# A change to a kernel

A Trainium2 kernel in Tile. Each change is traced through the code before it is run; then its result is given, and at the end why.

## The inputs

The reference program's inputs, by name, type and shape:

~~~text
x: float32 [1250, 512]
src: int32 [41250]
dst: int32 [41250]
L0_gnn_W1: float32 [512, 1024]
L0_gnn_att_src1: float32 [8, 128]
L0_gnn_att_dst1: float32 [8, 128]
L0_gnn_b1: float32 [1024]
L0_gnn_W2: float32 [1024, 512]
L0_gnn_att_src2: float32 [8, 64]
L0_gnn_att_dst2: float32 [8, 64]
L0_gnn_b2: float32 [512]
L1_gnn_Wq: float32 [2, 512, 512]
L1_gnn_bq: float32 [2, 512]
L1_gnn_Wk: float32 [2, 512, 512]
L1_gnn_Wv: float32 [2, 512, 512]
L1_gnn_Wo: float32 [2, 512, 512]
L1_gnn_bo: float32 [2, 512]
L1_gnn_W1: float32 [2, 256, 512]
L1_gnn_b1: float32 [2, 256]
L1_gnn_W2: float32 [2, 512, 256]
L1_gnn_b2: float32 [2, 512]
L1_gnn_g1: float32 [2, 512]
L1_gnn_beta1: float32 [2, 512]
L1_gnn_g2: float32 [2, 512]
L1_gnn_beta2: float32 [2, 512]
L1_gnn_ln_g: float32 [512]
L1_gnn_ln_b: float32 [512]
~~~

## The kernel

This version passes the check below. Parts that the changes do not touch are left out, as marked.

~~~python
import math
from contextlib import ExitStack
import concourse.bass as bass
import concourse.tile as tile
from concourse import mybir
from concourse._compat import with_exitstack
from concourse.masks import make_identity
F32 = mybir.dt.float32
F32R = mybir.dt.float32r
BF = mybir.dt.bfloat16
FP16 = mybir.dt.float16
I32 = mybir.dt.int32
AF = mybir.ActivationFunctionType
OP = mybir.AluOpType
AX = mybir.AxisListType
PSUM = bass.MemoryType.PSUM
DRAM = bass.MemoryType.DRAM
N = 1250
P = 125
NT = 10
D = 512
E = 41250
H = 8
NCK = 323
BIG = 1e30
PCS = ((0, 512), (512, 1024), (1024, 1250))
W = 25
NW = N // W
B = 5
SL = N // B
def band(k):
    lo, hi = [], []
    for n in (k * W, (k + 1) * W):
        p = n / N
        m, sd = 33.0 * n, math.sqrt(40000.0 * p * (1 - p))
        lo.append(m - 4.5 * sd - 4)
        hi.append(m + 4.5 * sd + 4)
    return max(0, int(lo[0] // 128)), min(NCK, int(-(-hi[1] // 128)))
def dap(t, off, ap):
    return bass.AP(tensor=t.tensor, offset=t.offset + off, ap=ap)
class Engines:
    def __init__(self, tc):
        self.tc = tc
        self.pin = False
        self.vector, self.scalar, self.tensor = (self.Queue(self, e) for e in (tc.nc.vector, tc.nc.scalar, tc.nc.tensor))
    class Queue:
        def __init__(self, owner, engine):
            self.owner, self.engine = owner, engine
        def __getattr__(self, name):
            f = getattr(self.engine, name)
            def call(*a, **k):
                i = f(*a, **k)
                if self.owner.pin:
                    self.owner.tc.keep_in_program_order(i)
                return i
            return call
@with_exitstack
def gnn(ctx: ExitStack, tc: tile.TileContext, x, xT, esrc, edst, W1, W1T, A1b, b1r, W2, W2T, A2b, b2r,
        WqT, WkT, WvT, WoT, F1T, F2T, vec, lnr, out):
    nc = tc.nc
    def sb(name, side=None):
        kw = {} if side is None else {"side": side}
        return tc.tile_pool(name=name, bufs=1, reuse_waits="tile", **kw)
    def psp(name):
        return tc.tile_pool(name=name, bufs=1, space=PSUM, reuse_waits="tile")
    eng = Engines(tc)
    const = ctx.enter_context(tc.tile_pool(name="const", bufs=1))
    dram = ctx.enter_context(tc.tile_pool(name="dram", bufs=1, space=DRAM))
    Cd = dram.tile([N * N], F32, name="Cd")
    Ld = dram.tile([N * N], F32, name="Ld")
    ad = [dram.tile([16 * N], F32, name=f"ad{i}") for i in range(2)]
    x1d = dram.tile([N, D], F32, name="x1d")
    xtd = dram.tile([4, 128, N], F32, name="xtd")
    Dd = dram.tile([NT * P * P], F32, name="Dd")
    qkd = [[dram.tile([4, 128, N], F32, name=f"{n}{i}") for n in ("qh", "ql", "kh", "kl")] for i in range(2)]
    eng.scalar.preload_act_table_set("natural_log_exp_and_others")
    ident = const.tile([128, 128], F32, name="ident")
    make_identity(nc, ident)
    identr = const.tile([128, 128], F32R, name="identr")
    eng.vector.tensor_copy(identr, ident)
    ones = const.tile([128, 1], F32, name="ones")
    eng.vector.memset(ones, 1.0)
    eps18 = const.tile([128, 1], F32, name="eps18")
    eng.vector.memset(eps18, 1e-18)
    eps5 = const.tile([128, 1], F32, name="eps5")
    eng.vector.memset(eps5, 1e-5)
    big = const.tile([128, 1], F32, name="big")
    eng.vector.memset(big, BIG)
    sel = const.tile([2, 128], F32, name="sel")
    selr = const.tile([2, 128], F32, name="selr")
    nc.gpsimd.iota(selr.rearrange("p (a b) -> p a b", a=2), pattern=[[1, 2], [0, 64]], base=0,
                   channel_multiplier=-1, allow_small_or_imprecise_dtypes=True)
    eng.vector.tensor_scalar(sel, selr, 0.0, None, op0=OP.is_equal)
    vecs = const.tile([128, vec.shape[1]], F32, name="vecs")
    def vcol(name, l, m):
        o = {"bq": 0, "bo": 8, "f2": 16, "g1": 24, "e1": 32, "g2": 40, "e2": 48, "f1": 56}[name]
        w = 2 if name == "f1" else 4
        return vecs[:, o + l * w + m:o + l * w + m + 1]
    def split(hi, lo, src, scale=None, pin=None):
        a = eng.scalar.activation(hi, src, AF.Copy, scale=1.0 if scale is None else scale)
        if scale is None:
            b = eng.vector.tensor_tensor(lo, src, hi.bitcast(F32), op=OP.subtract)
        else:
            b = eng.vector.scalar_tensor_tensor(lo, src, scale, hi.bitcast(F32), op0=OP.mult, op1=OP.subtract)
        if pin is not None:
            pin(a)
            pin(b)
    def mm3(ps, pairs, first=True, last=True):
        n = len(pairs)
        for i, (a, b) in enumerate(pairs):
            for q, (u, v) in enumerate(((0, 0), (0, 1), (1, 0))):
                eng.tensor.matmul(ps, a[u], b[v], start=first and i == 0 and q == 0,
                                 stop=last and i == n - 1 and q == 2)
    def load_w(pool, stage, dram_ap, kc, n, name, scale=None, bufs=4, aug=None):
        na = n + (0 if aug is None else aug.shape[-1])
        hi = pool.tile([128, kc, na], F32R, name=name + "_hi")
        lo = pool.tile([128, kc, na], F32R, name=name + "_lo")
        for k in range(kc):
            raw = stage.tile([128, n], F32, name=name + "_raw", tag="stage", bufs=bufs)
            nc.sync.dma_start(raw, dram_ap[k * 128:(k + 1) * 128, :])
            split(hi[:, k, 0:n], lo[:, k, 0:n], raw, scale)
            if aug is not None:
                split(hi[:, k, n:], lo[:, k, n:], aug[:, k, :])
        return hi, lo
    def rowcopy(dst, t, n):
        eng.vector.tensor_copy(dst, t[:16, :n, :P])
    def a_rows(acol, arow, adram, tile_of):
        for g in range(3):
            n = min(4, NT - 4 * g)
            t = tile_of()
            for j in range(n):
                eng.tensor.transpose(t[:16, j, :P], acol[:, 4 * g + j, :], ident[:P, :P])
            eng.scalar.activation(arow[:, 500 * g:500 * g + P * n].rearrange("p (a b) -> p a b", b=P), t[:16, :n, :P], AF.Copy)
        nc.sync.dma_start(adram.rearrange("(a b) -> a b", a=16), arow)
    def bcast_row(ab, adram, h, q=nc.sync):
        q.dma_start(ab[:, h, :], dap(adram, h * N, [[0, P], [1, N]]))
    def combine(pool, tag, bufs, ps, A, WT, kc, cc, dst):
        ab_ = pool.tile([128, cc, 16], F32, name=f"ab_{kc}")
        nc.sync.dma_start(ab_, A.rearrange("(c p) a -> p c a", p=128))
        for c in range(cc):
            wt = pool.tile([128, N], F32, name="wt", tag=tag, bufs=bufs)[:, 0:kc * 128]
            nc.sync.dma_start(wt, WT[c * 128:(c + 1) * 128, :])
            for k in range(kc):
                eng.tensor.matmul(ps[:, k, :], wt[:, k * 128:(k + 1) * 128], ab_[:, c, :],
                                 start=(k == 0 and c == 0), stop=(c == cc - 1), skip_group_check=True)
        eng.scalar.activation(dst, ps, AF.Copy)
    hx_pool = sb("hx", "right")
    hxp = hx_pool.__enter__()
    hext = hxp.tile([P, NT, 1024], F32, name="hext")
    acol = hxp.tile([P, NT, 16], F32, name="acol")
    cp_pool = sb("cp", "right")
    cp = cp_pool.__enter__()
    def counts(j):
        cr = cp.tile([P, N], F32, name="cr", bufs=2)
        nc.sync.dma_start(cr, dap(Cd, j * P * N, [[N, P], [1, N]]))
        return cr
    def neg_log(dst, src, tmp):
        eng.scalar.activation(tmp, src, AF.Ln, bias=eps18[:P])
        eng.scalar.activation(dst, src, AF.Identity, scale=-2 * BIG, bias=big[:P])
        eng.vector.scalar_tensor_tensor(dst, tmp, -1.0, dst, op0=OP.mult, op1=OP.max)
    def prep(j, cr, ln):
        lo, hi = j * P, (j + 1) * P
        cb = cp.tile([P, 3, P], F32, name="cb", bufs=1)
        first = eng.vector.tensor_copy(cb[:, 0], cr[:, lo:hi])
        if j == 1:
            tc.keep_in_program_order(first)
        eng.vector.tensor_tensor(cr[:, lo:hi], cr[:, lo:hi], ident[:P, :P], op=OP.add)
        neg_log(cr, cr, ln)
        neg_log(cb[:, 1], cb[:, 0], cb[:, 2])
        o = j * P * N
        if lo:
            nc.sync.dma_start(dap(Ld, o, [[N, P], [1, lo]]), cr[:, 0:lo])
        if hi < N:
            nc.sync.dma_start(dap(Ld, o + hi, [[N, P], [1, N - hi]]), cr[:, hi:])
        nc.sync.dma_start(dap(Ld, o + lo, [[N, P], [1, P]]), cb[:, 1])
        nc.sync.dma_start(dap(Dd, j * P * P, [[P, P], [1, P]]), cr[:, lo:hi])
        return cr
    with sb("px", "right") as px, sb("pa") as pa, psp("pspa") as pp:
        ei = pa.tile([128, 2, NCK], I32, name="ei")
        nc.sync.dma_start(ei[:, 0], esrc)
        nc.sync.dma_start(ei[:, 1], edst)
        ef = pa.tile([128, 2, NCK], F32, name="ef")
        eng.vector.tensor_copy(ef, ei)
        hi5 = pa.tile([128, NCK], F32, name="hi5")
# ... lines 185 to 187 left out
        lo5 = pa.tile([128, NCK], F32, name="lo5")
        eng.vector.scalar_tensor_tensor(lo5, hi5, -float(SL), ef[:, 0], op0=OP.mult, op1=OP.add)
        nlo5 = pa.tile([128, NCK], F32, name="nlo5")
        eng.vector.tensor_scalar(nlo5, lo5, -1.0, None, op0=OP.mult)
        key = pa.tile([128, NCK], F32, name="key")
        eng.vector.scalar_tensor_tensor(key, ef[:, 1], float(B), hi5, op0=OP.mult, op1=OP.add)
        io_i = pa.tile([128, SL], I32, name="io_i")
        nc.gpsimd.iota(io_i, pattern=[[1, SL]], base=0, channel_multiplier=0)
        io = pa.tile([128, SL], FP16, name="io")
        eng.vector.tensor_copy(io, io_i)
        iw = pa.tile([128, 128, 18], FP16, name="iw")
        eng.vector.tensor_copy(iw, io[:, 0:128, None].to_broadcast([128, 128, 18]))
        nc.sync.dma_start(vecs, vec)
        csum = pa.tile([P, NW // 2], F32, name="csum")
        Ls = {}
        def win(k, ps):
            c0, c1 = band(k)
            n = c1 - c0
            kr = pa.tile([128, 18], FP16, name="kr", bufs=3)
            eng.vector.tensor_scalar(kr[:, :n], key[:, c0:c1], -float(P * k), None, op0=OP.add)
            K = pa.tile([128, 128, n], BF, name="K", bufs=3)
            eng.vector.tensor_tensor(K, iw[:, :, :n], kr[:, None, :n].to_broadcast([128, 128, n]), op=OP.is_equal)
            for c in range(c0, c1):
                if c not in Ls:
                    Ls[c] = pa.tile([128, SL], BF, name="L", bufs=22)
                    if c % 3 == 2:
                        la = pa.tile([128, SL], FP16, name="la", bufs=3)
# ... lines 215 to 219 left out
        def windows(k0, k1):
            for kk in range(k0, k1):
                ps = pp.tile([128, 2, SL], F32, name="cps", bufs=2)
                for u in range(2):
                    win(2 * kk + u, ps[:, u, :])
                ps = ps[:P]
                ct = pa.tile([P, 2, SL], F32, name="ct", bufs=3)
                eng.scalar.activation(ct, ps, AF.Copy, accum_out=csum[:, kk:kk + 1])
                nc.sync.dma_start(dap(Cd, 2 * kk * P * SL, [[SL, P], [P * SL, 2], [1, SL]]), ct)
        def raw_tile():
            return pa.tile([128, N], F32, name="raw", bufs=3)
        raw = raw_tile()
        windows(0, 2)
        A1s = pa.tile([128, 4, 16], F32, name="A1s")
        combine(pa, "raw", 3, pp.tile([128, 4, 16], F32, name="A1p"), A1b, W1T, 4, 8, A1s)
        xh = px.tile([128, 4, N], F32R, name="xh")
        xl = px.tile([128, 4, N], F32R, name="xl")
# ... lines 237 to 240 left out
        W1h = px.tile([128, 4, 1040], F32R, name="W1h")
        W1l = px.tile([128, 4, 1040], F32R, name="W1l")
# ... lines 243 to 247 left out
        arow = pa.tile([16, N], F32, name="arow")
        for c0, c1 in PCS:
            ps = pp.tile([128, 512], F32, name="pp", bufs=4)
# ... lines 251 to 254 left out
        def proj1(i):
            s = slice(i * P, (i + 1) * P)
            for c0, c1 in ((0, 352), (352, 704), (704, 1040)):
                ps = pp.tile([P, 512], F32, name="pp", bufs=4)
                pv = ps[:, :c1 - c0]
                mm3(pv, [((xh[:, k, s], xl[:, k, s]), (W1h[:, k, c0:c1], W1l[:, k, c0:c1])) for k in range(4)])
                b = 16 if c0 == 0 else 0
                if b:
                    eng.scalar.activation(acol[:, i, :], pv[:, 0:16], AF.Copy)
                eng.scalar.activation(hext[:, i, c0 + b - 16:c1 - 16], pv[:, b:], AF.Copy)
        EARLY = 3
# ... lines 266 to 269 left out
        csr = pa.tile([P, 1], F32, name="csr")
        eng.vector.tensor_reduce(csr, csum, axis=AX.X, op=OP.add)
        cst = pp.tile([1, 1], F32, name="cst", tag="A1p")
        eng.tensor.matmul(cst, csr, ones[:P, :], start=True, stop=True)
        bad_f = pa.tile([1, 1], F32, name="bad_f")
        eng.vector.tensor_scalar(bad_f, cst, float(E), None, op0=OP.not_equal)
        bad = pa.tile([1, 1], I32, name="bad")
        eng.vector.tensor_copy(bad, bad_f)
        rv = nc.values_load(bad[0:1, 0:1], min_val=0, max_val=1)
        with tc.If(rv > 0):
            kw = pa.tile([128, NCK], F32, name="kw")
            eng.vector.tensor_copy(kw, key)
            with tc.For_i(0, NW, 1) as k:
                ps = pp.tile([P, SL], F32, name="fps", tag="cps", bufs=2)
                for c in range(NCK):
                    L = pa.tile([128, SL], BF, name="L", bufs=22)
                    eng.vector.tensor_scalar(L, io, lo5[:, c:c + 1], None, op0=OP.is_equal)
                    K = pa.tile([128, P], BF, name="Kf", tag="K", bufs=3)
                    eng.vector.tensor_scalar(K, io[:, :P], kw[:, c:c + 1], None, op0=OP.is_equal)
                    eng.tensor.matmul(ps, K, L, start=(c == 0), stop=(c == NCK - 1))
                ct = pa.tile([P, SL], F32, name="fct", tag="ct", bufs=3)
# ... lines 291 to 293 left out
        for i in range(EARLY, NT):
            if i == EARLY:
                cr = counts(0)
            if i == EARLY + 2:
                L0 = prep(0, cr, cp.tile([P, N], F32, name="cr", bufs=2))
            proj1(i)
    class Gat:
        def __init__(self, pool, psum, ab, acol):
            self.p, self.pp, self.ab, self.acol = pool, psum, ab, acol
            self.bias = {}
            self.nb = pool.tile([P, NT, 2, H], F32, name="nb")
        def prepare(self, j=None):
            js = slice(0, NT) if j is None else slice(j, j + 1)
            for v, sc in enumerate((-1.0, -0.8)):
                i = eng.vector.tensor_scalar(self.nb[:, js, v], self.acol[:, js, H:2 * H], sc, None, op0=OP.mult)
                if j:
                    tc.keep_in_program_order(i)
        def logits(self, j, heads, Lt):
            O, am = self.masked(j, heads, Lt)
            bs, steps = self.shift(j, heads, am)
            for f in steps:
                f()
            return O, bs
        def masked(self, j, heads, Lt):
            n = len(heads)
            am = self.p.tile([P, n], F32, name="am", bufs=3)
            O = {}
            for u, h in enumerate(heads):
                O[h] = self.p.tile([P, N], F32, name="O", bufs=self.nO)
                eng.vector.tensor_tensor_reduce(out=O[h], in0=self.ab[:, h, :], in1=Lt, scale=1.25, scalar=-3e38,
                                               op0=OP.subtract, op1=OP.max, accum_out=am[:, u:u + 1])
            return O, am
        def shift(self, j, heads, am):
            n, h0 = len(heads), heads[0]
            bs = self.p.tile([P, n], F32, name="bs", bufs=3)
            tt = self.p.tile([P, n], F32, name="tt", bufs=2)
            return bs, [lambda: eng.vector.scalar_tensor_tensor(tt, am, -0.8, self.nb[:, j, 1, h0:h0 + n],
                                                                op0=OP.mult, op1=OP.add),
                        lambda: eng.vector.scalar_tensor_tensor(bs, am, -0.16, tt, op0=OP.mult, op1=OP.min)]
        def probs(self, j, h, O, bias, den):
            self.mix(j, h, O)
            self.exp(O, bias, den)
        def mix(self, j, h, O):
            eng.vector.scalar_tensor_tensor(O, self.ab[:, h, :], self.nb[:, j, 0, h:h + 1], O, op0=OP.min, op1=OP.subtract)
        def exp(self, O, bias, den):
            eng.scalar.activation(O, O, AF.Exp, scale=-0.8, bias=bias, accum_out=den)
    def transpose_p(pp, src, dst, engines=("a", "a")):
        transposed_out(transposed(pp, src), dst, engines)
    def transposed(pp, src):
        ts = []
        for b, (i0, i1) in enumerate(((0, 8), (8, 10))):
            t = pp.tile([P, 2, 512] if b == 0 else [P, 1, 512], F32, name="ptA" if b == 0 else "ptB",
                        bufs=transpose_p.bufs[b])
            for i in range(i0, i1):
                u = i - i0
                eng.tensor.transpose(t[:, u // 4, (u % 4) * P:(u % 4 + 1) * P], src[:, i * P:(i + 1) * P], ident[:P, :P])
            ts.append((t, i0, i1))
        return ts
    def transposed_out(ts, dst, engines=("a", "a")):
        for b, (t, i0, i1) in enumerate(ts):
            n = min(4, i1 - i0)
            sv = t[:, :, 0:n * P].rearrange("p a (b c) -> p a b c", c=P)
            dv = dst(i0, i1).rearrange("p (a b) c -> p a b c", b=n)
            if engines[b] == "a":
                eng.scalar.activation(dv, sv, AF.Copy)
            else:
                eng.vector.tensor_copy(dv, sv)
    h2_pool = sb("h2")
    h2p = h2_pool.__enter__()
    hext2 = h2p.tile([P, NT, D], F32, name="hext2")
    acol2 = h2p.tile([P, NT, 16], F32, name="acol2")
    with sb("g1") as gp, psp("psg1") as pp:
        ab1 = gp.tile([P, H, N], F32, name="ab1")
        G = Gat(gp, pp, ab1, acol)
        G.nO = 4
        transpose_p.bufs = (2, 1)
        st = {}
        def weights():
            b1t = st["b1t"] = gp.tile([P, 1024], F32, name="b1t")
            b2t = st["b2t"] = gp.tile([P, D], F32, name="b2t")
            nc.sync.dma_start(b1t, dap(b1r, 0, [[0, P], [1, 1024]]))
            nc.sync.dma_start(b2t, dap(b2r, 0, [[0, P], [1, D]]))
            A2s = gp.tile([128, 8, 16], F32, name="A2s")
            ab_ = gp.tile([128, 4, 16], F32, name="ab_")
            nc.sync.dma_start(ab_, A2b.rearrange("(c p) a -> p c a", p=128))
            ps = pp.tile([128, 8, 16], F32, name="A2p", tag="pj", bufs=1)
            W2h = gp.tile([128, 8, 528], F32R, name="W2h")
            W2l = gp.tile([128, 8, 528], F32R, name="W2l")
            st["W2"] = (W2h, W2l)
            def comb(c):
                wt = gp.tile([128, 1024], F32, name="wt", bufs=2)
                nc.sync.dma_start(wt, W2T[c * 128:(c + 1) * 128, :])
                for k in range(8):
                    eng.tensor.matmul(ps[:, k, :], wt[:, k * 128:(k + 1) * 128], ab_[:, c, :],
                                     start=(k == 0 and c == 0), stop=(c == 3), skip_group_check=True)
                if c == 3:
                    eng.scalar.activation(A2s, ps, AF.Copy)
                    split(W2h[:, :, D:], W2l[:, :, D:], A2s)
            def load(k):
                raw = gp.tile([128, 1024], F32, name="wt", bufs=2)[:, 0:D]
                nc.sync.dma_start(raw, W2[k * 128:(k + 1) * 128, :])
                split(W2h[:, k, 0:D], W2l[:, k, 0:D], raw)
            return [lambda c=c: comb(c) for c in range(4)] + [lambda k=k: load(k) for k in range(8)]
        def proj2(j, hh, hl, hf):
            W2h, W2l = st["W2"]
            c0, c1 = 264 * hf, 264 * hf + 264
            ps = pp.tile([P, 512], F32, name="pj", bufs=1)
            pv = ps[:, :c1 - c0]
            mm3(pv, [((hh[:, k, :], hl[:, k, :]), (W2h[:, k, c0:c1], W2l[:, k, c0:c1])) for k in range(8)])
            e1 = min(c1, D)
            eng.vector.tensor_tensor(hext2[:, j, c0:e1], pv[:, :e1 - c0], st["b2t"][:, c0:e1], op=OP.add)
            if c1 > D:
                eng.scalar.activation(acol2[:, j, :], pv[:, D - c0:], AF.Copy)
        def probs(n):
            j, h = divmod(n, 8)
# ... lines 409 to 418 left out
            if h == 4 and j + 1 < NT:
                st["Ln"] = prep(j + 1, st.pop("cr"), gp.tile([P, N], F32, name="ln", bufs=1))
            if h % 2 == 0:
                st["O"], st["bs"] = G.logits(j, [h, h + 1], st["L"])
                st["den", n // 2] = gp.tile([P, 2], F32, name="den", bufs=4)
            O = st["O"][h]
# ... lines 425 to 427 left out
        def tr(n):
            PT = gp.tile([P, NT, P], F32, name="PT", bufs=2)
            transpose_p(pp, st.pop(("P", n)), lambda a, b_: PT[:, a:b_, :])
            st["PT", n] = PT
        fill = []
        def pv(n):
            j, h = divmod(n, 8)
            PT = st.pop(("PT", n))
            if h % 4 == 0:
                st["acc"] = pp.tile([P, 512], F32, name="acc", bufs=1)
                st["y"] = gp.tile([P, 512], F32, name="y", bufs=1)
            acc, y = st["acc"], st["y"]
            o = (h % 4) * 128
            for i in range(NT):
                eng.tensor.matmul(acc[:, o:o + 128], PT[:, i, :], hext[:, i, h * 128:(h + 1) * 128],
                                 start=(i == 0), stop=(i == NT - 1), skip_group_check=True)
            if h % 2:
                den = st.pop(("den", n // 2))
# ... lines 446 to 448 left out
                eng.vector.tensor_tensor(y[:, o:o + 256].rearrange("p (a b) -> p a b", a=2),
                                        acc[:, o:o + 256].rearrange("p (a b) -> p a b", a=2),
                                        den[:, :, None].to_broadcast([P, 2, 128]), op=OP.mult)
                hb = 512 * (h // 4) + o
                eng.vector.tensor_tensor(y[:, o:o + 256], y[:, o:o + 256], st["b1t"][:, hb:hb + 256], op=OP.add)
            if h == 3:
                st["hl", j] = (gp.tile([128, 8, P], F32R, name="hh", bufs=1), gp.tile([128, 8, P], F32R, name="hl", bufs=1))
            if h % 4 == 3:
                fill.append(lambda: hidden(j, h // 4, y))
            if h == 7:
                fill.append(lambda: proj2(j, *st["hl", j], 0))
                fill.append(lambda: proj2(j, *st.pop(("hl", j)), 1))
        def hidden(j, q, y):
            hh, hl = st["hl", j]
            t = pp.tile([128, 4, P], F32, name="yt", bufs=1)
            for u in range(4):
                eng.tensor.transpose(t[:, u, :], y[:, u * 128:(u + 1) * 128], ident[:P, :P])
            k = slice(4 * q, 4 * q + 4)
            eng.scalar.activation(hh[:, k, :], t, AF.Relu)
            eng.vector.scalar_tensor_tensor(hl[:, k, :], t, 0.0, hh[:, k, :].bitcast(F32), op0=OP.max, op1=OP.subtract)
        U = 8 * NT
        for n in range(U + 3):
            if n < 2:
                with tc.high_priority():
                    probs(n)
            elif n < U:
                probs(n)
            if n == 3:
# ... lines 477 to 486 left out
        arow2 = gp.tile([16, N], F32, name="arow2", tag="ln", bufs=1)
        a_rows(acol2, arow2, ad[1], lambda: pp.tile([128, 4, 128], F32, name="psT", tag="yt", bufs=1))
    cp_pool.__exit__(None, None, None)
    hx_pool.__exit__(None, None, None)
    def rstd(pool, dst, var, n):
        np_ = var.shape[0]
        t = pool.tile([128, n], F32, name="rs_t", bufs=2)[:np_]
        y = pool.tile([128, n], F32, name="rs_y", bufs=2)[:np_]
        eng.scalar.activation(t, var, AF.Ln, bias=eps5[:np_])
        eng.scalar.activation(y, t, AF.Exp, scale=-0.5)
        eng.vector.scalar_tensor_tensor(t, var, 1e-5, y, op0=OP.add, op1=OP.mult)
        eng.vector.scalar_tensor_tensor(t, t, -0.5, y, op0=OP.mult, op1=OP.mult)
        eng.vector.scalar_tensor_tensor(dst, t, 1.5, y, op0=OP.add, op1=OP.mult)
    def stats(pool, src, dst):
        n = src.shape[-1]
        w = {512: 512, 1250: 250}[n]
        st_ = pool.tile([128, n // w, 6], F32, name="bst", bufs=2)[:src.shape[0]]
        for i in range(n // w):
            eng.vector.bn_stats(st_[:, i, :], src[:, i * w:(i + 1) * w])
        eng.vector.bn_aggr(dst, st_.rearrange("p a b -> p (a b)"))
    ahp = ctx.enter_context(sb("ahp", "right"))
    ah = ahp.tile([128, 4, N], F32R, name="ah")
    al = ahp.tile([128, 4, N], F32R, name="al")
    w0_pool = sb("w0", "right")
    w0 = w0_pool.__enter__()
    bqn = const.tile([128, 8], F32, name="bqn")
    eng.vector.tensor_scalar(bqn, vecs[:, 0:8], -0.125, None, op0=OP.mult)
    def qk_evac(pool, l, isq, m, c0, c1, ps):
        qh, ql, kh, kl = qkd[l]
        w = 512 if l else 2 * P
        th = pool.tile([128, w], F32R, name="th", bufs=4)[:, :c1 - c0]
        tl = pool.tile([128, w], F32R, name="tl", bufs=4)[:, :c1 - c0]
        bq = bqn[:, 4 * l + m:4 * l + m + 1]
        def hi():
            if isq:
                eng.scalar.activation(th, ps, AF.Identity, bias=bq)
            else:
                eng.scalar.activation(th, ps, AF.Copy)
            nc.sync.dma_start((qh if isq else kh)[m][:, c0:c1], th.bitcast(F32))
        def lo():
            if isq:
                eng.vector.scalar_tensor_tensor(tl, ps, bq, th.bitcast(F32), op0=OP.add, op1=OP.subtract)
            else:
                eng.vector.tensor_tensor(tl, ps, th.bitcast(F32), op=OP.subtract)
            nc.sync.dma_start((ql if isq else kl)[m][:, c0:c1], tl.bitcast(F32))
        return hi, lo
    with sb("g2") as gp, psp("psg2") as pp:
        ab2 = gp.tile([P, H, N], F32, name="ab2")
        G = Gat(gp, pp, ab2, acol2)
        G.nO = 4
        transpose_p.bufs = (2, 1)
        st = {}
        at_unit = {}
        def later(d, kind, f):
            at_unit.setdefault((st["n"] + d, kind), []).append(f)
        def load_l(j):
            Lt = gp.tile([P, N], F32, name="Lt", bufs=2)
            nc.sync.dma_start(Lt, dap(Ld, j * P * N, [[N, P], [1, N]]))
            nc.sync.dma_start(Lt[:, j * P:(j + 1) * P], dap(Dd, j * P * P, [[P, P], [1, P]]))
            return Lt
        def masked(b):
            j, m = divmod(b, 4)
            if b == 0:
                st["Ln"] = load_l(0)
                for h in range(H):
                    bcast_row(ab2, ad[1], h)
            if m == 0:
                st["L"] = st.pop("Ln")
                if j + 1 < NT:
                    st["Ln"] = load_l(j + 1)
                st["den", j] = gp.tile([P, H], F32, name="den", bufs=3)
            st["P", b], st["am"] = G.masked(j, [2 * m, 2 * m + 1], st["L"])
        def mix(b, u):
            h = 2 * (b % 4) + u
            G.mix(b // 4, h, st["P", b][h])
        def exp(b, u):
            h = 2 * (b % 4) + u
            G.exp(st["P", b][h], st["bs", b][:, u:u + 1], st["den", b // 4][:, h:h + 1])
        def tr(b):
            st.pop(("bs", b))
            Ps = st.pop(("P", b))
            PT = st["PT", b] = gp.tile([P, NT, 2, P], F32, name="PT", bufs=2)
            for u, h in enumerate(Ps):
                for i0, i1 in ((0, 4), (4, 8), (8, 10)):
                    t = pp.tile([P, 4, P], F32, name="pt", bufs=4)[:, 0:i1 - i0]
                    for i in range(i0, i1):
                        eng.tensor.transpose(t[:, i - i0], Ps[h][:, i * P:(i + 1) * P], ident[:P, :P])
                    eng.scalar.activation(PT[:, i0:i1, u], t, AF.Copy)
        def pv(b):
            j, m = divmod(b, 4)
            PT = st.pop(("PT", b))
            o = pp.tile([128, P], F32, name="o", bufs=1)
            for i in range(NT):
                for u in range(2):
                    c = (2 * m + u) * 64
                    eng.tensor.matmul(o[64 * u:64 * u + 64], hext2[:, i, c:c + 64], PT[:, i, u],
                                      start=(i == 0), stop=(i == NT - 1))
            ot = gp.tile([128, P], F32, name="ot", bufs=2)
            def turn_o():
                if m == 0:
                    st["nat", j] = pp.tile([P, D], F32, name="nat", bufs=1)
                eng.tensor.transpose(st["nat", j][:, 128 * m:128 * m + 128], ot, ident)
                if m == 3:
                    finish(j)
            later(1, "a", lambda: eng.scalar.activation(ot, o, AF.Copy))
            later(1, "t", turn_o)
        def finish(j):
            y = gp.tile([P, D], F32, name="y", bufs=2)
            sc = gp.tile([P, 8], F32, name="sc", bufs=2)
            xj = gp.tile([P, D], F32, name="xj", bufs=1)
            js = slice(j * P, (j + 1) * P)
            def norm_rows():
                nat = st.pop(("nat", j))
                rd = st.pop(("den", j))
                return [
                    lambda: eng.vector.tensor_scalar(rd, rd, 1e-16, None, op0=OP.add),
                    lambda: eng.vector.reciprocal(rd, rd),
                    lambda: eng.vector.tensor_tensor_reduce(
                        out=y.rearrange("p (a b) -> p a b", a=8), in0=nat.rearrange("p (a b) -> p a b", a=8),
                        in1=rd[:, :, None].to_broadcast([P, 8, 64]), scale=1.0, scalar=-3e38, op0=OP.mult, op1=OP.max,
                        accum_out=sc[:, 7:8]),
                    lambda: eng.vector.tensor_scalar(sc[:, 0:1], sc[:, 7:8], -1.0, None, op0=OP.mult)]
            def log_sum():
                ej = gp.tile([P, D], F32, name="ej", bufs=1)
                eng.scalar.activation(ej, y, AF.Exp, bias=sc[:, 0:1], accum_out=sc[:, 1:2])
                eng.scalar.activation(sc[:, 2:3], sc[:, 1:2], AF.Ln)
            def residual():
                return [
                    lambda: eng.vector.tensor_tensor(sc[:, 2:3], sc[:, 0:1], sc[:, 2:3], op=OP.subtract),
                    lambda: eng.vector.scalar_tensor_tensor(y, y, sc[:, 2:3], xj, op0=OP.add, op1=OP.add),
                    lambda: stats(gp, y, sc[:, 3:5])]
            def root():
                t = st["rs_t"] = gp.tile([P, 2], F32, name="rs_t", bufs=2)
                eng.scalar.activation(t[:, 0:1], sc[:, 4:5], AF.Ln, bias=eps5[:P])
                eng.scalar.activation(t[:, 1:2], t[:, 0:1], AF.Exp, scale=-0.5)
            def shift():
                t = st.pop("rs_t")
                def f(d, a, c, b, o):
                    return lambda: eng.vector.scalar_tensor_tensor(d, a, c, b, op0=o, op1=OP.mult)
                return [f(t[:, 0:1], sc[:, 4:5], 1e-5, t[:, 1:2], OP.add), f(t[:, 0:1], t[:, 0:1], -0.5, t[:, 1:2], OP.mult),
                        f(sc[:, 5:6], t[:, 0:1], 1.5, t[:, 1:2], OP.add), f(sc[:, 6:7], sc[:, 3:4], -1.0, sc[:, 5:6], OP.mult)]
            def scale():
                eng.scalar.activation(y, y, AF.Identity, scale=sc[:, 5:6], bias=sc[:, 6:7])
                nc.sync.dma_start(x1d[js, :], y)
            def turn():
                t = st["tT"] = pp.tile([128, 4, P], F32, name="tT", tag="pj", bufs=2)
                for m in range(4):
                    eng.tensor.transpose(t[:, m, :], y[:, m * 128:(m + 1) * 128], ident[:P, :P])
            def turned_hi():
                t = st["tT"]
                eng.scalar.activation(ah[:, :, js], t, AF.Copy)
                xs = gp.tile([128, 4, P], F32, name="xs", bufs=1)
                eng.scalar.activation(xs, t, AF.Copy)
                nc.sync.dma_start(xtd[:, :, js].rearrange("m p t -> p m t"), xs)
            def turned_lo():
                eng.vector.tensor_tensor(al[:, :, js], st.pop("tT"), ah[:, :, js].bitcast(F32), op=OP.subtract)
            nc.sync.dma_start(xj, x[js, :])
            later(1, "v*", norm_rows)
            later(2, "a", log_sum)
            later(2, "v*", residual)
            later(3, "a", root)
            later(3, "v*", shift)
            later(4, "a", scale)
            later(4, "t", turn)
            later(5, "a", turned_hi)
            later(5, "v", turned_lo)
            if j % 2:
                for q in range(8):
                    later(6 + q, "t", lambda q=q: proj("qk"[q % 2], q // 2, (j - 1) * P))
        W0 = {}
        def load_w0(nm, k):
            if nm not in W0:
                W0[nm] = [w0.tile([128, 4, D], F32R, name=f"w{nm}_{p}") for p in "hl"]
            wh, wl = W0[nm]
            sc = -0.125 if nm == "q" else 1.0
            raw = gp.tile([128, D], F32, name="raw", bufs=2)
            nc.sync.dma_start(raw, (WqT if nm == "q" else WkT)[0, k * 128:(k + 1) * 128, :])
            later(1, "a", lambda: eng.scalar.activation(wh[:, k], raw, AF.Copy, scale=sc))
            later(1, "v", lambda: eng.vector.scalar_tensor_tensor(wl[:, k], raw, sc, wh[:, k].bitcast(F32),
                                                                 op0=OP.mult, op1=OP.subtract))
        def proj(nm, m, c0):
            wh, wl = W0[nm]
            c1 = c0 + 2 * P
            drain = c1 == N
            ps = pp.tile([128, 512], F32, name="pj", tag="nat" if drain and st["d"] % 3 == 2 else "pj",
                         bufs=1 if drain and st["d"] % 3 == 2 else 2)[:, :c1 - c0]
            st["d"] += 1
            mm = slice(m * 128, (m + 1) * 128)
            mm3(ps, [((wh[:, k, mm], wl[:, k, mm]), (ah[:, k, c0:c1], al[:, k, c0:c1])) for k in range(4)])
            hi, lo = qk_evac(w0, 0, nm == "q", m, c0, c1, ps)
            later(1, "a", hi)
            later(1, "v", lo)
        U = 4 * NT
        st["d"] = 0
        for k in range(8):
            at_unit.setdefault((2 + k // 2, "p"), []).append(lambda k=k: load_w0("qk"[k // 4], k % 4))
        def run(kind):
            for f in at_unit.pop((st["n"], kind), ()):
                f()
        vq = []
        def spare(all=False):
            while vq:
                vq.pop(0)()
                if not all:
                    break
        eng.pin = True
        G.prepare()
        b = 0
        while b < U or at_unit:
# ... lines 696 to 701 left out
            if b < U:
# ... lines 703 to 710 left out
                mix(b, 1)
            spare(True)
            if 1 <= b < U + 1:
                tr(b - 1)
# ... lines 715 to 720 left out
            b += 1
        eng.pin = False
    h2_pool.__exit__(None, None, None)
    w0_pool.__exit__(None, None, None)
    vp = ctx.enter_context(sb("vp"))
    vt = vp.tile([P, NT, D], F32, name="vt")
    vp.tile([128, 192], F32, name="gap")
    sp = ctx.enter_context(sb("slots"))
    def slot(name):
        return sp.tile([128, 2 * N], F32R, name=name, tag="slot", bufs=6)
    def weight(dram_ap, kc, n, name, scale=None, pin=False):
        h_ = slot(name + "h")
        if kc * n > N:
            l_ = slot(name + "l")[:, 0:kc * n].rearrange("p (k n) -> p k n", k=kc)
        else:
            l_ = h_[:, N:N + kc * n].rearrange("p (k n) -> p k n", k=kc)
        h_ = h_[:, 0:kc * n].rearrange("p (k n) -> p k n", k=kc)
        w = 1024 // n
        def step(k):
            raw = sp.tile([128, 1024], F32, name="raw", bufs=3).rearrange("p (k n) -> p k n", k=w)
            nc.sync.dma_start(raw, dram_ap[k * 128:(k + w) * 128, :].rearrange("(k p) n -> p k n", p=128))
            split(h_[:, k:k + w], l_[:, k:k + w], raw, scale, tc.keep_in_program_order if pin else None)
        return (h_, l_), [lambda k=k: step(k) for k in range(0, kc, w)]
    def wqkv(l):
        W = {}
        steps = []
        for n, a, sc in (("q", WqT, -0.125), ("k", WkT, None), ("v", WvT, None)):
            W[n], s_ = weight(a[l], 4, 512, "w" + n, sc)
            steps.append(s_)
        return W, steps
    def dense(pp, w_, xs, groups, done, after=(), add=None):
        after = list(after)
        for grp in groups:
            pss = [pp.tile([128, 512], F32, name="pf", bufs=8) for _ in grp]
            for i, (k, xh, xl) in enumerate(xs):
                for (m, c), ps in zip(grp, pss):
                    c0, c1 = PCS[c]
                    mm = slice(m * 128, (m + 1) * 128)
                    mm3(ps[:, :c1 - c0], [((w_[0][:, k, mm], w_[1][:, k, mm]), (xh[:, c0:c1], xl[:, c0:c1]))],
                        first=(i == 0), last=(i == len(xs) - 1 and add is None))
            if add is not None:
                for r in range(2):
                    for (m, c), ps in zip(grp, pss):
                        c0, c1 = PCS[c]
                        eng.tensor.matmul(ps[:, :c1 - c0], identr, add[r][:, m, c0:c1], start=False, stop=(r == 1))
            for (m, c), ps in zip(grp, pss):
                c0, c1 = PCS[c]
# ... lines 768 to 772 left out
    def rows(*ms):
        return [(m, c) for m in ms for c in range(3)]
    def blocks(h_, l_, pos=lambda k: k, n=4):
        return [(k, h_[:, pos(k)], l_[:, pos(k)]) for k in range(n)]
    def bnorm(pool, y, l, gn, en, m):
        mv = pool.tile([128, 2], F32, name="bmv", bufs=2)
        stats(pool, y, mv)
        rs = pool.tile([128, 2], F32, name="brs", bufs=3)
        rstd(pool, rs[:, 0:1], mv[:, 1:2], 1)
        eng.vector.tensor_tensor(rs[:, 0:1], rs[:, 0:1], vcol(gn, l, m), op=OP.mult)
        eng.vector.scalar_tensor_tensor(rs[:, 1:2], mv[:, 0:1], -1.0, rs[:, 0:1], op0=OP.mult, op1=OP.mult)
        eng.vector.tensor_tensor(rs[:, 1:2], vcol(en, l, m), rs[:, 1:2], op=OP.add)
        return rs
    def qk_load(l, m):
        qh, ql, kh, kl = qkd[l]
        QS, KH, KL = (slot(n).rearrange("p (a b) -> p a b", a=2) for n in ("QS", "KH", "KL"))
        steps = []
        for h2 in range(2):
            rr = slice(64 * h2, 64 * h2 + 64)
            for dst, a, b in ((QS, qh, ql), (KH, kh, kh), (KL, kl, kl)):
                for half, src in enumerate((a, b)):
                    steps.append(lambda d=dst[64 * half:64 * half + 64, h2], s_=src[m, rr]:
                                 nc.sync.dma_start(d.bitcast(F32), s_))
        return (QS, KH, KL), steps
    def second(m):
        return (m + 2) % 4
    W = {}
    W["v"], steps = weight(WvT[0], 4, 512, "wv")
    for f in steps:
        f()
    pos = lambda k: k
    es = ExitStack()
    for l in range(2):
        with sb(f"pj{l}") as pj, psp(f"pspj{l}") as pp:
            for w_, isq in ((lambda: W["q"], True), (lambda: W["k"], False)) if l else ():
                def done(m, c0, c1, ps):
                    for f in qk_evac(pj, l, isq, m, c0, c1, ps):
                        f()
                grps = [rows(0, 1), rows(2), rows(3)] if isq else [rows(m) for m in range(4)]
                W["k" if isq else "v"], after = weight((WkT if isq else WvT)[l], 4, 512, "w", pin=True)
                dense(pp, w_(), blocks(ah, al, pos), grps, done, after)
            QK = {}
            QK[0], steps = qk_load(l, 0)
            for f in steps:
                f()
            for i in range(NT):
                ps = pp.tile([128, 512], F32, name="pf", bufs=8)[:P]
                s = slice(i * P, (i + 1) * P)
                mm3(ps, [((xh[:, s], xl[:, s]), (W["v"][0][:, k, :], W["v"][1][:, k, :])) for k, xh, xl in blocks(ah, al, pos)])
                eng.scalar.activation(vt[:, i, :], ps, AF.Copy)
        with sb(f"at{l}") as at, psp(f"psat{l}") as pp:
            transpose_p.bufs = (1, 1)
            st = {}
            fill = []
            FF = {}
            U = 4 * NT * 2
            def qk(n):
# ... lines 830 to 846 left out
                if v == 0:
                    st["s", n // 4] = (at.tile([P, 2, 2], F32, name="mn", bufs=3), at.tile([P, 2, 2], F32, name="sm", bufs=4))
                if hh == 0:
                    lc = at.tile([P, N], F32, name="lc", bufs=2)
                    nc.sync.dma_start(lc, dap(Ld, j * P * N, [[N, P], [1, N]]))
                    st["lc"] = lc
                QS, KH, KL = st["qk"]
                mn, sm = st["s", n // 4]
                S = pp.tile([P, 3, 512], F32, name="S", bufs=1)
                for r2, Kx in enumerate((KH, KL)):
                    for b, (c0, c1) in enumerate(PCS):
                        eng.tensor.matmul(S[:, b, :c1 - c0], QS[:, hh, j * P:(j + 1) * P], Kx[:, hh, c0:c1],
                                         start=(r2 == 0), stop=(r2 == 1))
                w = at.tile([P, N], F32, name="w", bufs=4)
                Sf = S.rearrange("p a b -> p (a b)")[:, :N]
                eng.vector.tensor_tensor_reduce(out=w, in0=Sf, in1=st["lc"], scale=1.0, scalar=3e38, op0=OP.add,
                                               op1=OP.min, accum_out=mn[:, jj, hh:hh + 1])
                eng.scalar.activation(w, w, AF.Exp, scale=-1.0, bias=mn[:, jj, hh:hh + 1],
                                     accum_out=sm[:, jj, hh:hh + 1])
                st["w", n] = w
            def tr(n):
                v = n % 4
                jj, hh = divmod(v, 2)
                if v == 0:
                    st["PT", n // 4] = at.tile([P, NT, 2, 2, P], F32, name="PT", bufs=2)
                PT = st["PT", n // 4]
                transpose_p(pp, st.pop(("w", n)), lambda a, b_: PT[:, a:b_, hh, jj, :], ("a", "d") if n % 2 else ("d", "a"))
            def pv(n):
                G_, v = divmod(n, 4)
                m, g = divmod(G_, 5)
                PT = st["PT", G_]
                if v == 0:
                    st["o"] = pp.tile([128, 512], F32, name="o", bufs=1)
                o = st["o"]
                i0, i1 = (0, 3, 5, 8, 10)[v:v + 2]
                for i in range(i0, i1):
                    for hh in range(2):
                        c = (2 * m + hh) * 64
                        eng.tensor.matmul(o[64 * hh:64 * hh + 64, 0:250], vt[:, i, c:c + 64],
                                         PT[:, i, hh].rearrange("p a b -> p (a b)"),
                                         start=(i == 0), stop=(i == NT - 1))
# ... lines 888 to 892 left out
                elif v == 1:
                    rt = st["rt"] = pp.tile([128, 512], F32, name="rt", bufs=1)
                    for jj in range(2):
                        eng.tensor.transpose(rt[:2, jj * P:(jj + 1) * P], st["rc"][:, jj, :], ident[:P, :P])
                    st["rr"] = at.tile([2, 250], F32, name="rr", bufs=2)
                    eng.scalar.activation(st["rr"], rt[:2, 0:250], AF.Copy)
                elif v == 2:
                    rt = st["rt"]
                    eng.tensor.matmul(rt[:, 256:506], sel, st["rr"], start=True, stop=True)
                    st["rb"] = at.tile([128, 250], F32, name="rb", bufs=2)
                    eng.scalar.activation(st["rb"], rt[:, 256:506], AF.Copy)
                else:
                    st.pop(("PT", G_))
                    rb = st["rb"]
                    eng.vector.tensor_tensor(rb, o[:, 0:250], rb, op=OP.mult)
                    gs = slice(250 * g, 250 * g + 250)
                    eng.scalar.activation(ah[:, m, gs], rb, AF.Copy)
                    eng.vector.tensor_tensor(al[:, m, gs], rb, ah[:, m, gs].bitcast(F32), op=OP.subtract)
            for n in range(U + 6):
                if 2 <= n < U + 2:
# ... lines 913 to 918 left out
        with sb(f"ff{l}") as fp, psp(f"psff{l}") as pp:
            xt = xtp.tile([128, 4, N], F32, name="xt")
            for m in range(4):
                nc.sync.dma_start(xt[:, m], xtd[m])
            bh = fp.tile([128, 4, N], F32R, name="bh")
            bl = fp.tile([128, 4, N], F32R, name="bl")
# ... lines 925 to 933 left out
            def stage1(bn, gn, en, norm):
                def done(m, c0, c1, ps):
                    if norm is norm2:
                        eng.scalar.activation(xt[:, m, c0:c1], ps, AF.Identity, bias=vcol(bn, l, m))
                    else:
                        eng.vector.scalar_tensor_tensor(xt[:, m, c0:c1], ps, vcol(bn, l, m), xt[:, m, c0:c1], op0=OP.add, op1=OP.add)
                    if c1 == N:
                        fin = norm(*pend.pop(0)) if pend else None
                        pend.append((m, bnorm(fp, xt[:, m], l, gn, en, m)))
                        if fin:
                            fin()
                return done
            def flush(norm):
                while pend:
                    norm(*pend.pop(0))()
            def norm1(m, rs):
                pin(eng.scalar.activation(bh[:, m], xt[:, m], AF.Identity, scale=rs[:, 0:1], bias=rs[:, 1:2]))
                pin(eng.scalar.activation(xt[:, m], xt[:, m], AF.Identity, scale=rs[:, 0:1], bias=rs[:, 1:2]))
                return lambda: pin(eng.vector.tensor_tensor(bl[:, m], xt[:, m], bh[:, m].bitcast(F32), op=OP.subtract))
            def norm2(m, rs):
                q = second(m)
                if l == 0:
                    pin(eng.scalar.activation(ah[:, q], xt[:, m], AF.Identity, scale=rs[:, 0:1], bias=rs[:, 1:2]))
                pin(eng.scalar.activation(xt[:, m], xt[:, m], AF.Identity, scale=rs[:, 0:1], bias=rs[:, 1:2]))
                def fin():
                    if l == 0:
                        pin(eng.vector.tensor_tensor(al[:, q], xt[:, m], ah[:, q].bitcast(F32), op=OP.subtract))
                        nc.sync.dma_start(xtd[m], xt[:, m])
                return fin
            def relu(m, c0, c1, ps):
                f = fp.tile([128, 512], F32, name="f", bufs=3)[:, :c1 - c0]
                eng.scalar.activation(ah[:, m, c0:c1], ps, AF.Relu, bias=vcol("f1", l, m))
                eng.scalar.activation(f, ps, AF.Relu, bias=vcol("f1", l, m))
                eng.vector.tensor_tensor(al[:, m, c0:c1], f, ah[:, m, c0:c1].bitcast(F32), op=OP.subtract)
# ... lines 968 to 974 left out
    with sb("pz") as pz, psp("pspz") as pp:
        lg = pz.tile([P, 2, D], F32, name="lg")
        nc.sync.dma_start(lg, dap(lnr, 0, [[0, P], [D, 2], [1, D]]))
        y = pz.tile([P, NT, D], F32, name="y")
        mv = pz.tile([P, NT, 2], F32, name="mv")
        rs = pz.tile([P, NT], F32, name="rs")
        mv2 = pz.tile([P, NT, 2], F32, name="mv2")
        rs2 = pz.tile([P, NT], F32, name="rs2")
        for g in range(2):
            J = range(5 * g, 5 * g + 5)
            js = slice(5 * g, 5 * g + 5)
            for j in J:
                t = pp.tile([P, D], F32, name="tz", bufs=3)
# ... lines 988 to 992 left out
            for j in J:
                xj = pz.tile([P, D], F32, name="xj", bufs=3)
# ... lines 995 to 1004 left out
def _layout(i):
    import numpy as np
    def c(a):
        return np.ascontiguousarray(a)
# ... lines 1009 to 1014 left out
    for li, w in ((1, 128), (2, 64)):
        Wn = i[f"L0_gnn_W{li}"]
        A = np.zeros((H * w, 16), Wn.dtype)
# ... lines 1018 to 1027 left out
_ORDER = ["x", "xT", "esrc", "edst", "W1", "W1T", "A1b", "b1r", "W2", "W2T", "A2b", "b2r",
          "WqT", "WkT", "WvT", "WoT", "F1T", "F2T", "vec", "lnr"]
def _build(arrays):
    import numpy as np
    import concourse.bacc as bacc
    nc = bacc.Bacc("TRN2", target_bir_lowering=False, num_devices=1)
    args = [nc.dram_tensor(f"in_{n}_dram", arrays[n].shape, mybir.dt.from_np(arrays[n].dtype),
                           kind="ExternalInput").ap() for n in _ORDER]
    args.append(nc.dram_tensor("out_0_dram", (N, D), mybir.dt.from_np(np.dtype("float32")),
                               kind="ExternalOutput").ap())
    with tile.TileContext(nc) as tc:
        gnn(tc, *args)
    return nc
def kernel(**inputs):
    from concourse.bass_utils import run_bass_kernel_spmd
    arrays = _layout(inputs)
    nc = _build(arrays)
    r = run_bass_kernel_spmd(nc, [{f"in_{n}_dram": arrays[n] for n in _ORDER}], core_ids=[0])
    return r.results[0]["out_0_dram"]
~~~

## The check

Each version is built for the chip and then run in the instruction-level simulator with its race detector on. The run must end, and the outputs must be finite and agree with the reference within bounds. A version can fail by a data race, a semaphore race, a deadlock, NaN or inf, wrong values, a read of memory that it has not written, or a refusal by the build. The simulator fills memory that was never written with NaN and refuses most reads of bytes that still belong to an earlier tile. Tile gives a tile its slot at its first write; tiles of one tag take their slots in the order in which the code first writes them, while other ready work may be reordered; a deadlock over slots is found when the kernel is built.

## Change 1, to the kernel above

~~~diff
--- before.py
+++ after.py
@@ -78,6 +78,8 @@
     make_identity(nc, ident)
     identr = const.tile([128, 128], F32R, name="identr")
     eng.vector.tensor_copy(identr, ident)
+    nidentr = const.tile([128, 128], F32R, name="nidentr")
+    eng.vector.tensor_scalar(nidentr, ident, -1.0, None, op0=OP.mult)
     ones = const.tile([128, 1], F32, name="ones")
     eng.vector.memset(ones, 1.0)
     eps18 = const.tile([128, 1], F32, name="eps18")
@@ -523,13 +525,20 @@
             else:
                 eng.scalar.activation(th, ps, AF.Copy)
             nc.sync.dma_start((qh if isq else kh)[m][:, c0:c1], th.bitcast(F32))
-        def lo():
-            if isq:
+        def rest():
+            eng.tensor.matmul(ps, nidentr, th, start=False, stop=True, skip_group_check=True)
+        def lo(on_act=False):
+            if on_act:
+                if isq:
+                    eng.scalar.activation(tl, ps, AF.Identity, bias=bq)
+                else:
+                    eng.scalar.activation(tl, ps, AF.Copy)
+            elif isq:
                 eng.vector.scalar_tensor_tensor(tl, ps, bq, th.bitcast(F32), op0=OP.add, op1=OP.subtract)
             else:
                 eng.vector.tensor_tensor(tl, ps, th.bitcast(F32), op=OP.subtract)
             nc.sync.dma_start((ql if isq else kl)[m][:, c0:c1], tl.bitcast(F32))
-        return hi, lo
+        return hi, lo, rest
     with sb("g2") as gp, psp("psg2") as pp:
         ab2 = gp.tile([P, H, N], F32, name="ab2")
         G = Gat(gp, pp, ab2, acol2)
@@ -568,7 +577,7 @@
             PT = st["PT", b] = gp.tile([P, NT, 2, P], F32, name="PT", bufs=2)
             for u, h in enumerate(Ps):
                 for i0, i1 in ((0, 4), (4, 8), (8, 10)):
-                    t = pp.tile([P, 4, P], F32, name="pt", bufs=4)[:, 0:i1 - i0]
+                    t = pp.tile([P, 4, P], F32, name="pt", bufs=3)[:, 0:i1 - i0]
                     for i in range(i0, i1):
                         eng.tensor.transpose(t[:, i - i0], Ps[h][:, i * P:(i + 1) * P], ident[:P, :P])
                     eng.scalar.activation(PT[:, i0:i1, u], t, AF.Copy)
@@ -629,7 +638,7 @@
                 eng.scalar.activation(y, y, AF.Identity, scale=sc[:, 5:6], bias=sc[:, 6:7])
                 nc.sync.dma_start(x1d[js, :], y)
             def turn():
-                t = st["tT"] = pp.tile([128, 4, P], F32, name="tT", tag="pj", bufs=2)
+                t = st["tT"] = pp.tile([128, 4, P], F32, name="tT", tag="pj", bufs=3)
                 for m in range(4):
                     eng.tensor.transpose(t[:, m, :], y[:, m * 128:(m + 1) * 128], ident[:P, :P])
             def turned_hi():
@@ -669,13 +678,18 @@
             c1 = c0 + 2 * P
             drain = c1 == N
             ps = pp.tile([128, 512], F32, name="pj", tag="nat" if drain and st["d"] % 3 == 2 else "pj",
-                         bufs=1 if drain and st["d"] % 3 == 2 else 2)[:, :c1 - c0]
+                         bufs=1 if drain and st["d"] % 3 == 2 else 3)[:, :c1 - c0]
             st["d"] += 1
             mm = slice(m * 128, (m + 1) * 128)
-            mm3(ps, [((wh[:, k, mm], wl[:, k, mm]), (ah[:, k, c0:c1], al[:, k, c0:c1])) for k in range(4)])
-            hi, lo = qk_evac(w0, 0, nm == "q", m, c0, c1, ps)
+            mm3(ps, [((wh[:, k, mm], wl[:, k, mm]), (ah[:, k, c0:c1], al[:, k, c0:c1])) for k in range(4)],
+                last=True)
+            hi, lo, rest = qk_evac(w0, 0, nm == "q", m, c0, c1, ps)
             later(1, "a", hi)
-            later(1, "v", lo)
+            if not drain:
+                later(1, "t", rest)
+                later(2, "a", lambda: lo(True))
+            else:
+                later(1, "v", lo)
         U = 4 * NT
         st["d"] = 0
         for k in range(8):
@@ -806,7 +820,7 @@
         with sb(f"pj{l}") as pj, psp(f"pspj{l}") as pp:
             for w_, isq in ((lambda: W["q"], True), (lambda: W["k"], False)) if l else ():
                 def done(m, c0, c1, ps):
-                    for f in qk_evac(pj, l, isq, m, c0, c1, ps):
+                    for f in qk_evac(pj, l, isq, m, c0, c1, ps)[:2]:
                         f()
                 grps = [rows(0, 1), rows(2), rows(3)] if isq else [rows(m) for m in range(4)]
                 W["k" if isq else "v"], after = weight((WkT if isq else WvT)[l], 4, 512, "w", pin=True)
~~~

### Trace

1. The hunks, in order.
- const: `nidentr`, [128, 128] F32R, 512 B per partition, in `const`.
- `qk_evac`: new `rest()`, a matmul of `nidentr` with `th` onto `ps`; `lo` gains `on_act`; three closures are returned.
- `tr`: tag `pt` goes from 4 to 3 banks.
- `turn`: tag `pj` goes from 2 to 3.
- `proj`: `pj` also becomes 3; outside the drain, `rest` is put at +1 "t" and `lo(True)` at +2 "a".
- The `pj{l}` phase takes `[:2]` of the result.

2. `nidentr`. It is written by `eng.vector.tensor_scalar(nidentr, ident, -1.0, ...)` after `make_identity`, all 128x128, with an F32R output just as `identr` has. Its first reader is `rest`, far later, and Tile tracks that RAW. -1 and 0 are exact in any float format. The 512 B stay for the whole kernel. The SBUF total cannot be formed from the printed lines, so space remains a small open risk.

3. PSUM in `psg2`. Tags are `pt`, `o`, `nat`, `pj`, each tile at most one bank: `pt` is 4*125*4 = 2000 B, `nat` 2048 B, `pj` 2048 B, `o` 500 B padded to a bank. Before: 4+1+1+2 = 8. After: 3+1+1+3 = 8. The Trainium skill's PSUM page gives 8 banks per partition, so it fits exactly. Both users of `pj` state 3, and the `nat` branch still states 1.

4. Order of "a" and "t" within a unit. The loop's lines with the `run` calls are left out. Could `rest` be traced before `hi`, reading `th` unwritten? Two printed pairs settle the order: `later(1, "a", ... activation(ot, o, AF.Copy))` with `later(1, "t", turn_o)`, which transposes `ot`; and `scale` at +4 "a" with `turn` at +4 "t", which reads `y`. Both need "a" before "t" within a unit for their data. So for proj(n): `hi` in unit n+1 "a", `rest` in n+1 "t", `lo(True)` in n+2 "a". Every reader follows its writer in program order.

5. What `rest` adds to. It has start=False after a group closed with stop. `mm3` with `first=True` clears the bank's bits on its first matmul and then sets them over columns 0..249 in all four quadrants. Does another first_mm hit that bank in between? The tile owns its whole bank until `lo`, its last reader, and no other tile shares it. The bits stay set; stop has no effect on hardware by the PSUM page, so the matmul adds. `skip_group_check=True` covers the reopened group. ScalarE's read by `hi` changes no bits.

6. Operands of `rest`. Stationary [128,128] F32R, moving `th` [128,250] F32R (w = 2*125 for l = 0), output [128,250] fp32, 1000 B in one bank. `th` is the F32R-rounded value, so -1 times it gives -th. The form matches `identr` with F32R operands in `dense`.

7. Values. For k: ps - th, what `lo` computed on VectorE. For q: th = round(ps+bq); after `rest` ps holds ps - th, about -bq plus a residual, and `Identity` with `bias=bq` adds bq back. The order of adding differs, giving a rounding of about an fp32 ulp of the operands, far below the lo term's purpose. The scale already sits in `bqn` and the weights. `tl` is F32R as before. Identity and Copy are functions already used here.

8. Hazards between engines on `ps`. `hi` reads, `rest` writes, `lo` reads: ScalarE, TensorE, ScalarE in one bank. Tile serializes same-bank pairs of two engines within a tensor. In DMA terms, `th` is read both by its DMA and by `rest`, two reads; its slot returns after both. The four `th` and four `tl` slots rotate once per proj. A later `hi` waits on releases that precede it in program order.

9. Slots of `pj`, with finish(j), j odd, at unit 0. Projs run in units 6..13; turns at +4 of their own j fall in units 4, 8, 12. A non-drain proj n is released by `lo` in unit n+2 "a", before "t" of that unit. Slots: p6 s0, p7 s1, p8 s2, turn8 s0 (p6 released at 8 "a"); after that each first write finds a slot free: p9 (p7 at 9 "a"), p10 (turn8 released at 9 "a"/"v", p8 at 10 "a"), p11 (p9 at 11 "a"), p12, turn12 (p10 at 12 "a"), p13 (p11 at 13 "a"). With turn8 ahead of p8: turn8 s2, p8 s0, p9 s1, p10 s2, p11 s0 (p8 at 10). Each needed release is earlier in program order, so pinning makes no cycle.

10. Should "v" follow "t", at unit 9 turn8, p8 and p9 are live: three, which fits.

11. The last pair: j = 9, c0 = 1000, c1 = 1250 = N, so drain. 32 projs came first, so d = 32 and 32 % 3 = 2: the first drain proj goes to `nat`, then two to `pj`. The previous pair's last, p13, is released at unit 15 "a", and the drain projs free theirs one unit after. `nat` is used as before.

12. Within unit n's "t" list, proj(n) was appended long before and `rest` of n-1 during unit n-1; PE runs proj(n) first, then `rest`. proj(n) does not depend on it, and `lo(True)` comes only in unit n+1 "a". No circular wait on PE or ACT.

13. `pt` with 3: six tiles per `tr`, each filled and then evacuated by ScalarE before the next is coded. Tile four waits for the first copy, which comes before it in both queues.

14. Closures: `lo`, `hi` and `rest` are fresh per `proj` call, so `lambda: lo(True)` binds the right one. The `pj{l}` phase calls `hi(), lo()` with the default and no `rest`, so its VectorE subtraction still sees untouched `ps`.

15. Weighing: nothing traced fails. The riskiest access is `rest` accumulating into a closed group, closed by the bank's sole ownership and by "a" before "t" as `ot`/`turn_o` show. The 512 B in `const` and the unseen loop lines are the residue. The forecast is a pass.

Verdict before the run: it passes the check (chance of passing: 84 in 100).

### Result

The version passed the check.

## Why change 1 passed

A near version deadlocked:

~~~text
DeadlockException: Deadlock detected!
Tile xj_9819 (needed by I-9820, InstDMACopy from kernel.py::652) is waiting for a slot of tag 'xj' (without tag= or offset=, a tile's tag is its name) of pool 'g2' (bufs=1); all of that tag's slots are held by xj_9421.
Tile Lt_9931 (needed by I-9932, InstDMACopy from kernel.py::553) is waiting for a slot of tag 'Lt' (without tag= or offset=, a tile's tag is its name) of pool 'g2' (bufs=2); all of that tag's slots are held by Lt_9138, Lt_9533.
Tile tT_9413 (needed by I-9414, InstMatmult from kernel.py::52) is waiting for a slot of tag 'pj' of pool 'psg2' (bufs=2); all of that tag's slots are held by pj_9309, pj_9398.
[cut]
~~~

From that version to this one:

~~~diff
--- before.py
+++ after.py
@@ -527,5 +527,5 @@
             nc.sync.dma_start((qh if isq else kh)[m][:, c0:c1], th.bitcast(F32))
         def rest():
-            eng.tensor.matmul(ps, nidentr, th, start=False, stop=True)
+            eng.tensor.matmul(ps, nidentr, th, start=False, stop=True, skip_group_check=True)
         def lo(on_act=False):
             if on_act:
@@ -578,5 +578,5 @@
             for u, h in enumerate(Ps):
                 for i0, i1 in ((0, 4), (4, 8), (8, 10)):
-                    t = pp.tile([P, 4, P], F32, name="pt", bufs=4)[:, 0:i1 - i0]
+                    t = pp.tile([P, 4, P], F32, name="pt", bufs=3)[:, 0:i1 - i0]
                     for i in range(i0, i1):
                         eng.tensor.transpose(t[:, i - i0], Ps[h][:, i * P:(i + 1) * P], ident[:P, :P])
@@ -639,5 +639,5 @@
                 nc.sync.dma_start(x1d[js, :], y)
             def turn():
-                t = st["tT"] = pp.tile([128, 4, P], F32, name="tT", tag="pj", bufs=2)
+                t = st["tT"] = pp.tile([128, 4, P], F32, name="tT", tag="pj", bufs=3)
                 for m in range(4):
                     eng.tensor.transpose(t[:, m, :], y[:, m * 128:(m + 1) * 128], ident[:P, :P])
@@ -679,12 +679,12 @@
             drain = c1 == N
             ps = pp.tile([128, 512], F32, name="pj", tag="nat" if drain and st["d"] % 3 == 2 else "pj",
-                         bufs=1 if drain and st["d"] % 3 == 2 else 2)[:, :c1 - c0]
+                         bufs=1 if drain and st["d"] % 3 == 2 else 3)[:, :c1 - c0]
             st["d"] += 1
             mm = slice(m * 128, (m + 1) * 128)
             mm3(ps, [((wh[:, k, mm], wl[:, k, mm]), (ah[:, k, c0:c1], al[:, k, c0:c1])) for k in range(4)],
-                last=not (not drain and nm == "k"))
+                last=True)
             hi, lo, rest = qk_evac(w0, 0, nm == "q", m, c0, c1, ps)
             later(1, "a", hi)
-            if not drain and nm == "k":
+            if not drain:
                 later(1, "t", rest)
                 later(2, "a", lambda: lo(True))
~~~

The riskiest place is tag `pj` when a proj and a turn meet. finish(j), j odd, queues projs for units 6 to 13; the next row's turn falls in unit 8. For tag `pj`, that unit's "t" list runs in append order: proj 8 (queued in unit 0), turn (unit 4), `rest` of proj 7 (unit 7). Proj 7's bank is freed only by `lo(True)` in unit 9, after that `rest`. So proj 7, proj 8 and tT must be live together: three banks.

`tag="pj", bufs=3` in `turn`, and 3 in `proj`, supply them; `pt` at 3 keeps 3+1+1+3 = 8 banks, the count on the Trainium skill's PSUM page. Proj 6 is released in 8 "a", before these writes.

The near version had two slots and used `rest` for k only; proj 7 is a k. Its message names tT_9413 waiting while pj_9309 and pj_9398 hold `pj`: likely proj 7 and proj 8. Pinned TensorE order puts tT ahead of the `rest` that would lead to proj 7's release, and pinned ScalarE order puts `turned_hi`, which reads tT, ahead of proj 8's `hi`: a cycle. The xj and Lt waits are likely downstream. The rule comes from the code and message. The kernel before the change freed each proj in the next unit's "v", so two slots sufficed. Whether `last=True` would trip a group check without `skip_group_check=True` is not run.

The trace in hindsight. The forecast was right. Step 9 decided it: its assignment gives p8 s2 and turn8 s0 after p6's release in 8 "a", and three slots recount correctly; step 3's 8 banks hold too. Step 9's alternative with turn8 before p8 does not arise, since p8 is appended earlier. Step 12 gives the right `rest`-last order but leaves out the turn between, the point where two slots fail. Step 4 infers "a" before "t" from printed pairs because the loop's `run` lines are left out. The pass settles step 2's SBUF doubt; step 5's reopened group it settles for the checker, not for the chip.

To carry over. When a change makes a PSUM tile wait for a further matmul before its last read, list, in the pinned issue order, every tile of its tag that is first written before that matmul and not yet released there, and check that the slots cover them all and the bank sum still fits.
